# A change to a kernel

A Trainium2 kernel in Tile. Each change is traced through the code before it is run; then its result is given, and at the end why.

## The inputs

From the reference program:

~~~python
kernel_name = 'mk_conv_preact_d2_conv_nhwc32_825e79'
~~~

The reference program's inputs, by name, type and shape:

~~~text
x: float32 [16, 256, 32, 32]
L0_conv_pos_embedding: float32 [1, 1024, 256]
L0_conv_w_qkv: float32 [256, 384]
L0_conv_w_out: float32 [128, 256]
L0_conv_b_out: float32 [256]
L0_conv_w_ff1: float32 [256, 128]
L0_conv_b_ff1: float32 [128]
L0_conv_w_ff2: float32 [128, 256]
L0_conv_b_ff2: float32 [256]
L0_conv_g1: float32 [256]
L0_conv_beta1: float32 [256]
L0_conv_g2: float32 [256]
L0_conv_beta2: float32 [256]
L1_conv_rel_h: float32 [1, 256, 1, 32]
L1_conv_rel_w: float32 [1, 256, 32, 1]
L1_conv_gate_w: float32 [256, 256, 3]
L1_conv_gate_b: float32 [256]
L1_conv_in_proj_w: float32 [1024, 256]
L1_conv_conv_w: float32 [512, 1, 4]
L1_conv_conv_b: float32 [512]
L1_conv_x_proj_w: float32 [144, 512]
L1_conv_dt_proj_w: float32 [512, 16]
L1_conv_dt_proj_b: float32 [512]
L1_conv_A_log: float32 [512, 64]
L1_conv_D: float32 [512]
L1_conv_out_proj_w: float32 [256, 512]
~~~

## The kernel

This version passes the check below.

~~~python
from contextlib import ExitStack
from functools import partial
from itertools import chain, cycle
import concourse.bass as bass
import concourse.tile as tile
from concourse import mybir
from concourse._compat import with_exitstack
from concourse.bass import ds, ts
from concourse.masks import make_identity
F32 = mybir.dt.float32
BF16 = mybir.dt.bfloat16
AF = mybir.ActivationFunctionType
ALU = mybir.AluOpType
AX = mybir.AxisListType
PSUM = bass.MemoryType.PSUM
DRAM = bass.MemoryType.DRAM
P = 128
C = 256
KC = C // P
L = 1024
HL = 512
NG = 16
HEADS, DH = 4, 32
INNER = HEADS * DH
NJ = L // P
DI = 512
ND = DI // P
NS = 64
RANK = 16
CONV = 4
TB = 512
NT = L // TB
SLOTS = 16
UNITS = ND * NT * 4 * 8
_COLS = {}
_n = 0
for _name, _w in (
    ("b_out", KC), ("b_ff2", KC), ("g1", KC), ("beta1", KC), ("g2", KC), ("beta2", KC),
    ("b_ff1", 1), ("conv_b", ND), ("dt_b", ND), ("D", ND),
    ("conv_w", ND * CONV), ("rel_h", KC * 32), ("rel_w", KC * 32), ("A_log", ND * NS),
):
    _COLS[_name] = (_n, _w)
    _n += _w
NV = _n
@with_exitstack
def attention_then_scan_kernel(
    ctx: ExitStack,
    tc: tile.TileContext,
    x: bass.AP,
    pos: bass.AP,
    w_qk: bass.AP,
    w_v: bass.AP,
    w_out: bass.AP,
    w_ff1: bass.AP,
    w_ff2: bass.AP,
    w_gate: bass.AP,
    w_in: bass.AP,
    w_x: bass.AP,
    w_dt: bass.AP,
    w_o: bass.AP,
    gate_bias: bass.AP,
    vecs: bass.AP,
    out: bass.AP,
):
    nc = tc.nc
    B = x.shape[0]
    def pool(name, bufs, **kw):
        return ctx.enter_context(tc.tile_pool(name=name, bufs=bufs, **kw))
    const = pool("const", 1)
    wts = pool("wts", 1)
    wide = pool("wide", 10)
    half = pool("half", 4)
    ptp = pool("ptp", 4)
    small = pool("small", 2)
    dutp = pool("dutp", 7)
    blk = pool("blk", 2)
    hst = pool("hst", 1)
    dram = pool("dram", 2, space=DRAM)
    dram1 = pool("dram1", 1, space=DRAM)
    aps = pool("aps", 4, space=PSUM)
    yps = pool("yps", 1, space=PSUM)
    accp = pool("accp", 1, space=PSUM)
    mm = pool("mm", 2, space=PSUM)
    alone = cycle((mm, aps, aps))
    beside = {"scan": False}
    def psum(name, dims=P):
        src = mm if beside["scan"] else next(alone)
        return src.tile([P, HL], F32, name=name, tag="mm" if src is mm else "a")[:dims]
    def work(name, n=L):
        return wide.tile([P, L + 2 + CONV], F32, name=name, tag="wide")[:, :n]
    def hwork(name):
        return half.tile([P, HL], F32, name=name, tag="half")
    def hs(h):
        return ts(h, HL)
    vec = const.tile([P, NV], F32, name="vec")
    nc.sync.dma_start(vec, vecs)
    def col(name, i=0, n=1):
        o, w = _COLS[name]
        assert i + n <= w
        return vec[:, o + i : o + i + n]
    gate_b = const.tile([1, C], F32, name="gate_b")
    nc.sync.dma_start(gate_b, gate_bias)
    one_row = const.tile([1, P], F32, name="one_row")
    nc.vector.memset(one_row, 1.0)
    ident = const.tile([P, P], F32, name="ident")
    make_identity(nc, ident)
    avg = const.tile([P, P], F32, name="avg")
    nc.vector.memset(avg, 1.0 / C)
    eps = const.tile([P, 1], F32, name="eps")
    nc.vector.memset(eps, 1e-5)
    cwh = const.tile([P, ND * CONV], F32, name="cwh")
    nc.vector.tensor_scalar(cwh, col("conv_w", 0, ND * CONV), 0.5, None, ALU.mult)
    cbh = const.tile([P, ND], F32, name="cbh")
    nc.vector.tensor_scalar(cbh, col("conv_b", 0, ND), 0.5, None, ALU.mult)
    a_neg = work("a_neg", ND * NS)
    nc.scalar.activation(a_neg, col("A_log", 0, ND * NS), AF.Exp)
    nc.vector.tensor_scalar(a_neg, a_neg, -1.0, None, ALU.mult)
    acol = const.tile([P, DI // 2], F32, name="acol")
    a2 = work("a2", 2 * P).rearrange("p (j n i) -> p j n i", j=2, i=2)
    for k in range(ND):
        ps = psum("acol_ps")[:, :64].rearrange("p (q s) -> p q s", q=4)
        nc.vector.memset(a2, 0.0)
        for j in range(2):
            nc.vector.tensor_copy(a2[:, j, :, j], a_neg[:, ts(k, NS)])
        for j in range(2):
            nc.tensor.matmul(
                ps, a2[:, j].rearrange("p n i -> p (n i)"),
                ident.rearrange("p (q j s) -> p q j s", q=4, j=2)[:, :, j],
                start=(j == 0), stop=(j == 1),
            )
        nc.scalar.copy(acol[:, ts(k, 64)].rearrange("p (q s) -> p q s", q=4), ps)
    pick = const.tile([P, 8, NS, 2], BF16, name="pick")
    for e in range(2):
        some = ident[ds(64 * e, 48), ds(64 * e, 48)].rearrange("p (r j i) -> p r i j", r=3, j=2)
        one = work("one", 16).rearrange("p (i j) -> p i j", j=2)[ds(64 * e, 48)]
        nc.vector.tensor_tensor(one, some[:, 0], some[:, 1], ALU.add)
        nc.vector.tensor_tensor(one, one, some[:, 2], ALU.add)
        nc.vector.tensor_copy(
            pick[ds(64 * e, 48)], one.unsqueeze(2).to_broadcast([48, 8, NS, 2])
        )
    par = const.tile([P, 2], F32, name="par")
    for j in range(2):
        nc.vector.tensor_reduce(par[:, j : j + 1], ident[:, j:P:2], AX.X, ALU.add)
    turn = const.tile([P, 4, 2, 16], F32, name="turn")
    grid = ident.rearrange("p (m e j) -> p e j m", e=4, j=2)
    for e in range(4):
        nc.vector.tensor_copy(turn[:, e], grid[:, e])
    ones = dram1.tile([1, L], F32, name="ones", tag="ones")
    t = work("ones_s")[:1]
    nc.vector.memset(t, 1.0)
    nc.sync.dma_start(ones, t)
    rel = dram1.tile([C, L], F32, name="rel", tag="rel")
    for k in range(KC):
        t = work("rel_s").rearrange("p (i j) -> p i j", j=32)
        rh = col("rel_h", 32 * k, 32).unsqueeze(1).to_broadcast([P, 32, 32])
        rw = col("rel_w", 32 * k, 32).unsqueeze(2).to_broadcast([P, 32, 32])
        nc.vector.tensor_copy(t, rh)
        nc.vector.tensor_tensor(t, t, rw, ALU.add)
        nc.sync.dma_start(rel[ts(k, P), :], t)
    def weights(*specs):
        w = wts.tile([P, 4672], F32, name="w", tag="w")
        at, views, fetches = 0, [], []
        for src, k in specs:
            n = src.shape[-1]
            if k == 0:
                v = w[: src.shape[0], at : at + n]
                at += n
            else:
                v = w[:, at : at + k * n].rearrange("p (k e) -> p k e", k=k)
                src = src.rearrange("(k p) e -> p k e", p=P)
                at += k * n
            views.append(v)
            fetches.append(partial(nc.sync.dma_start, v, src))
        return views, fetches
    def along(steps, fetches):
        for share in steps:
            if fetches:
                fetches.pop(0)()
            yield share
        assert not fetches
    def grouped(ap):
        return ap.rearrange("p (h g t) -> p h g t", g=NG, t=2)
    def over_group(s):
        return s.unsqueeze(1).unsqueeze(3).to_broadcast([P, L // (2 * NG), NG, 2])
    def group_norm(src, dst):
        def sum_of(part, s, k):
            view = part.rearrange("p (h g t) -> p g h t", g=NG, t=2)
            nc.vector.tensor_reduce(s[:, k, :], view, AX.XY, ALU.add)
        def mean_of(s, name):
            m = psum(f"{name}_ps")[:, :NG]
            for k in range(KC):
                nc.tensor.matmul(m, avg, s[:, k, :], start=(k == 0), stop=(k == KC - 1))
            return m
        per = C / (C * L / NG)
        s = small.tile([P, KC, NG], F32, name="gn_s", tag="gn_s")
        sum_of(src[0], s, 0)
        yield 1.2
        sum_of(src[1], s, 1)
        m = mean_of(s, "gn_m")
        yield 1.2
        s = small.tile([P, KC, NG], F32, name="gn_q", tag="gn_s")
        qs = []
        nc.vector.tensor_scalar(m, m, per, None, ALU.mult)
        for k in range(KC):
            nc.vector.tensor_tensor(grouped(dst[k]), grouped(src[k]), over_group(m), ALU.subtract)
            q = work("gn_sq")
            nc.scalar.activation(q, dst[k], AF.Square)
            qs.append(q)
            yield 1.2
        sum_of(qs[0], s, 0)
        yield 1.2
        sum_of(qs[1], s, 1)
        del qs, q
        v = mean_of(s, "gn_v")
        yield 1.2
        nc.scalar.activation(v, v, AF.Ln, bias=eps, scale=per)
        nc.scalar.activation(v, v, AF.Exp, scale=-0.5)
        yield 1.5
        for k in range(KC):
            nc.vector.tensor_tensor(grouped(dst[k]), grouped(dst[k]), over_group(v), ALU.mult)
            yield 1.2
    def layer_norm(src, dst, g, b):
        def mean_of(parts, name):
            m = psum(name)
            for k in range(KC):
                nc.tensor.matmul(m, avg, parts[k], start=(k == 0), stop=(k == KC - 1))
            return m
        def centre(h, m):
            qs = []
            for k in range(KC):
                d = dst[k][:, hs(h)]
                nc.vector.tensor_tensor(d, src[k][:, hs(h)], m, ALU.subtract)
                q = hwork("ln_sq")
                nc.scalar.activation(q, d, AF.Square)
                qs.append(q)
            return qs
        m = mean_of([t[:, hs(0)] for t in src], "ln_m")
        yield 1
        q0 = centre(0, m)
        m = mean_of([t[:, hs(1)] for t in src], "ln_m")
        yield 1.2
        q1 = centre(1, m)
        vs = [mean_of(q0, "ln_v")]
        yield 1.2
        vs.append(mean_of(q1, "ln_v"))
        yield 1
        for v in vs:
            nc.scalar.activation(v, v, AF.Ln, bias=eps)
        for v in vs:
            nc.scalar.activation(v, v, AF.Exp, scale=-0.5)
        yield 2
        for h in range(2):
            for k in range(KC):
                d = dst[k][:, hs(h)]
                nc.vector.tensor_tensor(d, d, vs[h], ALU.mult)
                nc.scalar.activation(d, d, AF.Identity, bias=col(b, k), scale=col(g, k))
            yield 1.2
    state = [dict() for _ in range(B)]
    def fetch(to, src, k):
        t = work("xs")
        nc.sync.dma_start(t, src[ts(k, P), :])
        to.append(t)
    def fetches(to, src, n=KC):
        return [partial(fetch, to, src, k) for k in range(n)]
    def first_norm(b):
        xs, tok = [], []
        kept = state[b]["kept"] = dram.tile([C, L], F32, name="kept", tag="kept")
        if "x" in state[b]:
            xs = state[b].pop("x")
        else:
            for go in fetches(xs, x[b]):
                go()
            yield 0.7
        gn = [work("gn") for _ in range(KC)]
        yield from along(group_norm(xs, gn), fetches(tok, pos))
        for k in range(KC):
            nc.vector.tensor_tensor(tok[k], tok[k], gn[k], ALU.add)
            nc.sync.dma_start(kept[ts(k, P), :], tok[k])
            yield 1.4
    def attention_layer(b):
        (wqk_s, wv_s, wout_s, wff1_s, wff2_s), bring = weights(
            (w_qk, KC), (w_v, KC), (w_out, 1), (w_ff1, KC), (w_ff2, 1)
        )
        kept = state[b]["kept"]
        if "tok" not in state[b]:
            for go in fetches(state[b].setdefault("tok", []), kept):
                go()
            yield 1
        tok = state[b].pop("tok")
        xn = [work("xn") for _ in range(KC)]
        yield from along(layer_norm(tok, xn, "g1", "beta1"), bring)
        vv = []
        for g in range(2):
            t = work("vv").rearrange("p (j h e) -> p j h e", j=NJ // 2, h=HEADS)
            nc.vector.memset(t[:, :, :, DH:], 1.0)
            ps = psum("v_ps").rearrange("p (j e) -> p j e", j=NJ // 2)
            for j in range(NJ // 2):
                for k in range(KC):
                    nc.tensor.matmul(
                        ps[:, j, :], xn[k][:, ts(g * (NJ // 2) + j, P)], wv_s[:, k, :],
                        start=(k == 0), stop=(k == KC - 1),
                    )
            nc.scalar.copy(t[:, :, :, :DH], ps.rearrange("p j (h d) -> p j h d", h=HEADS))
            vv.append(t)
            yield 1
        def query_key(pair):
            qa, ka = work("qa"), work("ka")
            for e in range(2):
                nc.sync.dma_start(ka[2 * DH * e + DH : 2 * DH * e + DH + 1], ones)
            for hf in range(2):
                ps = psum("qk_ps")
                for k in range(KC):
                    nc.tensor.matmul(
                        ps, wqk_s[:, k, ts(pair, P)], xn[k][:, hs(hf)],
                        start=(k == 0), stop=(k == KC - 1),
                    )
                for e in range(2):
                    o = 2 * DH * e
                    nc.scalar.activation(
                        qa[o : o + DH, hs(hf)], ps[o : o + DH], AF.Copy, scale=DH**-0.5
                    )
                    nc.scalar.copy(ka[o : o + DH, hs(hf)], ps[o + DH : o + 2 * DH])
                    yield 1
            return qa, ka
        ao = sums = None
        av = None
        def evacuate(pair, hf, e):
            h, o = 2 * pair + e, 2 * DH * e
            nc.scalar.copy(ao[ts(h, DH), hs(hf)], av[o : o + DH])
            nc.scalar.copy(sums[ts(h, DH), hs(hf)], av[o + DH : o + 2 * DH])
        for pair in range(HEADS // 2):
            qa, ka = yield from query_key(pair)
            mx = small.tile([P, 2, NJ, 2], F32, name="mx", tag="mx")
            waiting = []
            def maxima():
                for s, e, c, hf in waiting:
                    nc.vector.tensor_reduce(mx[:, e, c, hf : hf + 1], s, AX.X, ALU.max)
                waiting.clear()
            for c in range(NJ):
                for hf in range(2):
                    maxima()
                    for e in range(2):
                        r = ds(2 * DH * e, DH)
                        s = psum("s_ps")
                        nc.tensor.matmul(s, qa[r, ts(c, P)], ka[r, hs(hf)], start=True, stop=True)
                        waiting.append((s, e, c, hf))
                    yield 1.1
            maxima()
            neg = small.tile([P, 2, NJ], F32, name="neg", tag="neg")
            nc.vector.tensor_reduce(neg, mx, AX.X, ALU.max, negate=True)
            for e in range(2):
                o = 2 * DH * e + DH
                for hf in range(2):
                    row = psum("row_ps", 1)
                    for c in range(NJ // 2):
                        i = hf * (NJ // 2) + c
                        nc.tensor.matmul(
                            row[:, ts(c, P)], neg[:, e, i : i + 1], ident, start=True, stop=True
                        )
                    nc.scalar.copy(qa[o : o + 1, hs(hf)], row)
                yield 1.2
            if pair == 0:
                ao, sums = work("ao"), work("sums")
            for hf in range(2):
                pts = []
                def values(j):
                    for e in range(2):
                        nc.tensor.matmul(
                            av[ts(e, 2 * DH)],
                            vv[j // (NJ // 2)][:, j % (NJ // 2), 2 * pair + e, :], pts[e],
                            start=(j == 0), stop=(j == NJ - 1),
                        )
                    pts.clear()
                for j in range(NJ):
                    scores = []
                    for e in range(2):
                        r = ds(2 * DH * e, DH + 1)
                        s = psum("st_ps")
                        nc.tensor.matmul(s, ka[r, ts(j, P)], qa[r, hs(hf)], start=True, stop=True)
                        scores.append(s)
                    if j == 1:
                        av = accp.tile([P, HL], F32, name="av", tag="av")
                    if pts:
                        values(j - 1)
                    for s in scores:
                        pt = ptp.tile([P, HL], F32, name="pt", tag="pt")
                        nc.scalar.activation(pt, s, AF.Exp)
                        pts.append(pt)
                    if j == 0 and hf == 1:
                        evacuate(pair, 0, 1)
                    yield 1.5
                values(NJ - 1)
                evacuate(pair, hf, 0)
                yield 1
            evacuate(pair, 1, 1)
            yield 1
        den = dram.tile([2, HEADS, L], F32, name="den", tag="den")
        nc.sync.dma_start(den[0], sums[::DH, :])
        few = small.tile([P, HEADS * L // P], F32, name="few", tag="few")
        rows = [den[i].rearrange("h (p c) -> (h p) c", c=HEADS * L // P) for i in range(2)]
        yield 0.6
        nc.sync.dma_start(few, rows[0])
        yield 0.6
        tok = []
        for go in fetches(tok, kept):
            go()
            yield 0.8
        yield 0.8
        nc.vector.reciprocal(few, few)
        yield 0.6
        nc.sync.dma_start(rows[1], few)
        yield 0.6
        for h in range(HEADS):
            nc.sync.dma_start(sums[ts(h, DH)], den[1, h : h + 1].partition_broadcast(DH))
            if h % 2 == 1:
                yield 0.8
        yield 0.8
        yield 0.8
        outs = []
        for hf in range(2):
            nc.vector.tensor_tensor(ao[:, hs(hf)], ao[:, hs(hf)], sums[:, hs(hf)], ALU.mult)
            for k in range(KC):
                for i, ps in outs:
                    if i == k:
                        t = tok[k][:, hs(0)]
                        nc.vector.scalar_tensor_tensor(t, ps, col("b_out", k), t, ALU.add, ALU.add)
            outs.clear()
            for k in range(KC):
                ps = psum("o_ps")
                nc.tensor.matmul(ps, wout_s[:, 0, ts(k, P)], ao[:, hs(hf)], start=True, stop=True)
                outs.append((k, ps))
            yield 1.5
        for k, ps in outs:
            t = tok[k][:, hs(1)]
            nc.vector.scalar_tensor_tensor(t, ps, col("b_out", k), t, ALU.add, ALU.add)
        del outs, ps
        yield 1.2
        xs = []
        xn = [work("xn2") for _ in range(KC)]
        yield from along(layer_norm(tok, xn, "g2", "beta2"), fetches(xs, x[b]))
        hdn = work("hdn")
        f1 = []
        for hf in range(2):
            nc.vector.tensor_tensor(xs[hf], xs[hf], tok[hf], ALU.add)
            ps = psum("f1_ps")
            for k in range(KC):
                nc.tensor.matmul(
                    ps, wff1_s[:, k, :], xn[k][:, hs(hf)], start=(k == 0), stop=(k == KC - 1)
                )
            f1.append(ps)
            yield 1.5
        for hf in range(2):
            nc.scalar.activation(hdn[:, hs(hf)], f1[hf], AF.Gelu, bias=col("b_ff1"))
        yield 2
        outs = []
        for hf in range(3):
            for k, ps in enumerate(outs):
                t = xs[k][:, hs(hf - 1)]
                nc.vector.scalar_tensor_tensor(t, ps, col("b_ff2", k), t, ALU.add, ALU.add)
            outs = []
            for k in range(KC if hf < 2 else 0):
                ps = psum("f2_ps")
                nc.tensor.matmul(ps, wff2_s[:, 0, ts(k, P)], hdn[:, hs(hf)], start=True, stop=True)
                outs.append(ps)
            yield 1.2
        state[b]["xs"] = xs
        state[b]["xr"] = dram.tile([C, L], F32, name="xr", tag="xr")
    def scan_inputs(b):
        st = state[b]
        (win_s, wg_s, wx_s, wdt_s), bring = weights(
            (w_in, KC), (w_gate.rearrange("c t o -> c (t o)"), KC), (w_x, ND), (w_dt, 0)
        )
        wg_s = wg_s.rearrange("p k (t o) -> p k t o", t=3)
        xs = st.pop("xs")
        xp = [work("xp", L + 2) for _ in range(KC)]
        body = [t[:, 1 : L + 1] for t in xp]
        for t in xp:
            nc.vector.memset(t[:, 0:1], 0.0)
            nc.vector.memset(t[:, L + 1 : L + 2], 0.0)
        rels = []
        yield from along(
            group_norm(xs, body),
            [partial(nc.sync.dma_start, st["xr"][ts(k, P), :], xs[k]) for k in range(KC)]
            + fetches(rels, rel) + bring,
        )
        del xs
        for k in range(KC):
            nc.vector.tensor_tensor(body[k], body[k], rels[k], ALU.add)
            yield 1.4
        del rels
        zs = dram.tile([DI, L], F32, name="zs", tag="zs")
        ready = []
        def finish_z():
            for d, hf, z, t, ps in ready:
                nc.vector.scalar_tensor_tensor(z[:, hs(hf)], t, 1.0, ps, ALU.add, ALU.mult)
                if hf == 1:
                    nc.sync.dma_start(zs[ts(d, P), :], z)
            ready.clear()
        for d in range(ND):
            z = work("z")
            for hf in range(2):
                finish_z()
                ps = psum("z_ps")
                for k in range(KC):
                    nc.tensor.matmul(
                        ps, win_s[:, k, ds(DI + d * P, P)], body[k][:, hs(hf)],
                        start=(k == 0), stop=(k == KC - 1),
                    )
                t = hwork("z_t")
                nc.scalar.activation(t, ps, AF.Tanh, scale=0.5)
                ready.append((d, hf, z, t, ps))
                yield 1
        del z, t, ps
        us, ups = [], []
        ud = dram.tile([DI, L], F32, name="ud", tag="ud")
        gs = dram.tile([C, L], F32, name="gs", tag="gs")
        def project(d, hf):
            if hf == 0:
                ups.append(work("up", L + CONV - 1))
                nc.vector.memset(ups[d][:, : CONV - 1], 0.0)
                us.append(work("u"))
            ps = psum("u_ps")
            for k in range(KC):
                nc.tensor.matmul(
                    ps, win_s[:, k, ts(d, P)], body[k][:, hs(hf)],
                    start=(k == 0), stop=(k == KC - 1),
                )
            last = d * CONV + CONV - 1
            nc.scalar.copy(ups[d][:, ds(CONV - 1 + hf * HL, HL)], ps)
            nc.scalar.activation(
                us[d][:, hs(hf)], ps, AF.Identity,
                bias=cbh[:, d : d + 1], scale=cwh[:, last : last + 1],
            )
        def tap(d, t):
            i = d * CONV + t
            u = us[d]
            nc.vector.scalar_tensor_tensor(
                u, ups[d][:, t : t + L], cwh[:, i : i + 1], u, ALU.mult, ALU.add
            )
        gates = {}
        def gate(o, hf, q):
            if (hf, q) == (0, 0):
                gates["g"] = work("g")
            if q == 0:
                gates["ps"] = psum("g_ps")
            g, ps = gates["g"], gates["ps"]
            first = o * HL + hf * 2 + q
            for i in range(3 * KC):
                k, t = divmod(i, 3)
                nc.tensor.matmul(
                    ps[:, ts(q, C)], xp[k][:, ds(first + t, P, 4)], wg_s[:, k, t, :],
                    start=(i == 0), stop=False,
                )
            nc.tensor.matmul(ps[:, ts(q, C)], one_row, gate_b, start=False, stop=True)
            if q == 1:
                nc.scalar.activation(g[:, hs(hf)], ps, AF.Tanh, scale=0.5)
                if hf == 1:
                    nc.sync.dma_start(gs[ts(o, P), :], g)
        finish_z()
        project(0, 0)
        yield 1
        project(0, 1)
        yield 1
        for d in range(ND):
            for t in range(2):
                tap(d, t)
                if d + 1 < ND:
                    project(d + 1, t)
                yield 1.6
            tap(d, 2)
            nc.scalar.activation(ups[d][:, :L], us[d], AF.Tanh)
            gate(d // 2, d % 2, 0)
            yield 1.6
            nc.vector.scalar_tensor_tensor(us[d], ups[d][:, :L], 1.0, us[d], ALU.add, ALU.mult)
            ups[d] = None
            nc.sync.dma_start(ud[ts(d, P), :], us[d])
            gate(d // 2, d % 2, 1)
            yield 1.6
        gates.clear()
        del xp, body
        dt, bc = work("dt"), work("bc")
        for hf in range(2):
            for dst, lo, n in ((dt, 0, RANK), (bc, RANK, 2 * NS)):
                ps = psum("x_ps", n)
                for d in range(ND):
                    nc.tensor.matmul(
                        ps, wx_s[:, d, lo : lo + n], us[d][:, hs(hf)],
                        start=(d == 0), stop=(d == ND - 1),
                    )
                nc.scalar.copy(dst[:n, hs(hf)], ps)
                yield 1.6
        rows = dram.tile([2 * NS, L], F32, name="rows", tag="rows")
        nc.sync.dma_start(rows, bc)
        dps = dram.tile([ND * 3 * P, L], BF16, name="dps", tag="dps")
        dus = dram.tile([ND * NT * P, TB], F32, name="dus", tag="dus")
        dpv = dps.rearrange("(k q e p x) t -> k p e q x t", k=ND, q=4, e=2, p=3)
        duv = dus.rearrange("(k t d) c -> k d t c", k=ND, t=NT)
        def begin(d, hf):
            ps = psum("d_ps")
            nc.tensor.matmul(ps, wdt_s[:, ts(d, P)], dt[:RANK, hs(hf)], start=True, stop=True)
            e = hwork("sp_e")
            nc.scalar.activation(e, ps, AF.Abs, bias=col("dt_b", d))
            nc.scalar.activation(e, e, AF.Exp, scale=-1.0)
            return ps, e
        def more(d, ps, e):
            s = hwork("sp_s")
            nc.scalar.activation(s, e, AF.Copy, bias=1.0)
            nc.scalar.activation(ps, ps, AF.Relu, bias=col("dt_b", d))
            return ps, e, s
        def rest(ps, e, s):
            nc.vector.scalar_tensor_tensor(ps, s, 1.0, ps, ALU.subtract, ALU.subtract)
            nc.vector.tensor_tensor(ps, ps, e, ALU.subtract)
        items = [begin(0, 0)]
        yield 1
        for d in range(ND):
            items = [more(d, *items[0]), begin(d, 1)]
            yield 1
            items[1] = more(d, *items[1])
            rest(*items[0])
            yield 1.4
            rest(*items[1])
            for ps, e, s in items:
                nc.scalar.activation(s, s, AF.Ln)
            yield 1.7
            pc = [ptp.tile([P, L], BF16, name="pc", tag="pt") for _ in range(3)]
            for hf, (ps, e, s) in enumerate(items):
                nc.vector.tensor_tensor(ps, s, ps, ALU.subtract)
                nc.scalar.copy(pc[0][:, hs(hf)], ps)
            yield 1.4
            du = work("du")
            for hf, (ps, e, s) in enumerate(items):
                nc.vector.tensor_tensor(du[:, hs(hf)], us[d][:, hs(hf)], ps, ALU.mult)
            nc.sync.dma_start(duv[d], du.rearrange("d (t c) -> d t c", t=NT))
            yield 1.4
            for hf, (ps, e, s) in enumerate(items):
                nc.vector.tensor_tensor(ps, ps, pc[0][:, hs(hf)], ALU.subtract)
                nc.scalar.copy(pc[1][:, hs(hf)], ps)
            yield 1.4
            for hf, (ps, e, s) in enumerate(items):
                nc.vector.tensor_tensor(pc[2][:, hs(hf)], ps, pc[1][:, hs(hf)], ALU.subtract)
            items, ps, e, s = [], None, None, None
            for p in range(3):
                for e in range(2):
                    nc.sync.dma_start(dpv[d, p, e], pc[p][e:P:2])
            if d + 1 < ND:
                items = [begin(d + 1, 0)]
            yield 1.4
        st.update(zs=zs, gs=gs, ud=ud, rows=rows, dps=dps, dus=dus)
        st["ys"] = dram.tile([DI, L], F32, name="ys", tag="ys")
        yield 1
    GATE = 26.6
    def gate_and_store(b):
        st = state[b]
        (wo_s,), bring = weights((w_o, ND))
        ys, us, zs, gs, xs = [], [], [], [], []
        come = [
            partial(fetch, to, st[name], d)
            for d in range(ND) for to, name in ((ys, "ys"), (us, "ud"), (zs, "zs"))
        ]
        come.insert(1, bring[0])
        for go in come[:4]:
            go()
            yield 0.7
        come = come[4:] + [
            partial(fetch, to, st[name], k) for k in range(KC) for to, name in ((gs, "gs"), (xs, "xr"))
        ]
        for d in range(ND):
            come.pop(0)()
            nc.vector.scalar_tensor_tensor(us[d], us[d], col("D", d), ys[d], ALU.mult, ALU.add)
            ys[d] = None
            yield 1.3
            come.pop(0)()
            nc.vector.tensor_tensor(us[d], us[d], zs[d], ALU.mult)
            zs[d] = None
            yield 1.3
            if d + 1 < ND:
                come.pop(0)()
                yield 0.7
        if b + 2 < B:
            come += fetches(state[b + 2].setdefault("tok", []), state[b + 2]["kept"])
        ready = []
        def finish():
            for o, hf, ps in ready:
                nc.vector.scalar_tensor_tensor(ps, gs[o][:, hs(hf)], 1.0, ps, ALU.add, ALU.mult)
                t = xs[o][:, hs(hf)]
                nc.vector.scalar_tensor_tensor(t, ps, 0.25, t, ALU.mult, ALU.add)
                if hf == 1:
                    nc.sync.dma_start(out[b, ts(o, P), :], xs[o])
            ready.clear()
        for o in range(KC):
            for hf in range(2):
                ps = psum("m_ps")
                for q in range(2):
                    first = o * HL + hf * 2 + q
                    for d in range(ND):
                        nc.tensor.matmul(
                            ps[:, ts(q, C)], us[d][:, ds(first, P, 4)], wo_s[:, d, :],
                            start=(d == 0), stop=(d == ND - 1),
                        )
                    if q == 0:
                        finish()
                    if come:
                        come.pop(0)()
                    yield 1.1
                ready.append((o, hf, ps))
        finish()
        del ps
        yield 1
        st.clear()
    units = [
        (b, t, k, q, i)
        for b in range(B) for t in range(NT) for k in range(ND) for q in range(4) for i in range(8)
    ]
    blocks, loaded, decays = {}, {}, {}
    now = {}
    def load(n):
        b, t, k, q, i = units[n]
        st = state[b]
        if (k, q, i) == (0, 0, 0):
            bt = blk.tile([P, TB], F32, name="bt", tag="bt")
            ct = blk.tile([P, TB], F32, name="ct", tag="ct")
            for v, lo in ((bt, 0), (ct, NS)):
                src = st["rows"][lo : lo + NS, ts(t, TB)]
                nc.sync.dma_start(v, src.unsqueeze(1).to_broadcast([NS, 2, TB]))
            blocks[b, t] = {"bt": bt, "ct": ct}
        if i == 0:
            pieces = blk.tile([P, TB], BF16, name="pieces", tag="pieces")
            for e in range(2):
                src = st["dps"][ds(((k * 4 + q) * 2 + e) * 48, 48), ts(t, TB)]
                nc.sync.dma_start(pieces[ds(64 * e, 48)], src)
            blocks[b, t, k, q] = pieces
        du = dutp.tile([P, 2, TB], F32, name="dub", tag="dub")
        src = st["dus"][ts(k * NT + t, P)].rearrange(
            "(q j i e) c -> q i j (e c)", q=4, j=2, i=8
        )[q, i]
        nc.sync.dma_start(
            du.rearrange("p e c -> p (e c)"),
            src.unsqueeze(0).to_broadcast([NS, 2, 2 * TB]),
        )
        loaded[n] = du
    def inputs(n):
        b, t = units[n][:2]
        for e in range(2):
            v = loaded[n][:, e, :]
            nc.gpsimd.tensor_tensor(v, v, blocks[b, t]["bt"], ALU.mult)
    def decay(n):
        b, t, k, q, i = units[n]
        pieces = blocks[b, t, k, q]
        decays[n] = [aps.tile([P, TB], F32, name="a", tag="a") for _ in range(2)]
        for e in (1, 0):
            a, r = decays[n][e], ds(64 * e, 48)
            w = pick[r, i].rearrange("p n j -> p (n j)")
            nc.tensor.matmul(a, w, pieces[r], start=True, stop=True)
        for e, a in enumerate(decays[n]):
            at = 64 * k + 16 * q + 2 * i + e
            nc.scalar.activation(a, a, AF.Exp, scale=acol[:, at : at + 1])
    def scan(n, e):
        b, t, k, q, i = units[n]
        if (i, e) == (0, 0):
            if (t, k, q) == (0, 0, 0):
                now["last"] = blk.tile([P, DI // 2], F32, name="last", tag="last")
            now["h", q % 2] = hst.tile([P, SLOTS, TB], F32, name=f"h{q % 2}", tag=f"h{q % 2}")
        at = 64 * k + 16 * q + 2 * i + e
        first = now["last"][:, at : at + 1] if t else 0.0
        nc.vector.tensor_tensor_scan(
            now["h", q % 2][:, 2 * i + e, :], decays[n][e], loaded[n][:, e, :], first,
            ALU.mult, ALU.add,
        )
        if e == 1:
            del decays[n], loaded[n]
    def spread_c(b, t):
        if t == 0:
            now["cd"] = hst.tile([P, TB // 16, P], F32, name="cd", tag="cd")
            nc.gpsimd.memset(now["cd"], 0.0)
        ct = blocks[b, t]["ct"].rearrange("p (a c e) -> p a c e", c=4, e=4)
        for c in range(4):
            for j in range(2):
                nc.scalar.activation(
                    now["cd"][:, :, 40 * c + j : 40 * c + j + 7 : 2], ct[:, :, c],
                    AF.Identity, scale=par[:, j : j + 1],
                )
    def outputs(b, t, k, q):
        if (k, q) == (0, 0):
            now["yb"] = yps.tile([P, HL], F32, name="yb", tag="yb")
            nc.vector.memset(now["yb"][:, 256:], 0.0)
        cd, yb, hbuf = now["cd"], now["yb"], now["h", q % 2]
        out4 = yb[:, 256:].rearrange("p (j a m e) -> p a e j m", a=2, j=2, e=4)
        if t == 0:
            nc.scalar.copy(now["last"][:, ds(64 * k + 16 * q, 16)], hbuf[:, :, TB - 1])
        for half in range(2):
            for s in range(4):
                for c in range(4):
                    for g in range(4):
                        at = 128 * s + 64 * half + 16 * g + 4 * c
                        nc.tensor.matmul(
                            yb[ts(g, 32), ts(s, 64)],
                            cd[:, at // 16, ts(c, 32)], hbuf[:, :, at : at + 4],
                            start=(c == 0), stop=(c == 3),
                        )
                if s == 1:
                    yield
            y2 = blk.tile([P, 256], F32, name="y2", tag="y2")
            nc.scalar.copy(y2, yb[:, :256])
            yield
            for e in range(4):
                for s in range(4):
                    nc.tensor.matmul(
                        out4[32 * s : 32 * s + 16, half, e],
                        y2[:, 64 * s + e : 64 * s + 64 : 4], turn[:, e],
                        start=True, stop=True,
                    )
            if half == 0:
                yield
        yo = blk.tile([P, 256], F32, name="yo", tag="yo")
        nc.scalar.copy(yo, yb[:, 256:])
        yield
        to = state[b]["ys"][ds(k * P + 32 * q, 32), ts(t, TB)].rearrange(
            "(j i) (s c) -> s i j c", j=2, s=4
        )
        for s in range(4):
            nc.sync.dma_start(
                to[s], yo[32 * s : 32 * s + 16].rearrange("p (j c) -> p j c", j=2)
            )
    def prepare(b):
        return chain(first_norm(b), attention_layer(b), scan_inputs(b))
    steps = sum(prepare(0))
    AHEAD, LEAD = 6, 4
    beside["scan"] = True
    for n in range(AHEAD):
        load(n)
    for n in range(LEAD):
        inputs(n)
    for n in range(2):
        decay(n)
    running = []
    side, rate, due = iter(()), 0.0, 0.0
    for n, (b, t, k, q, i) in enumerate(units):
        at = n % UNITS
        if at == 0:
            parts = [prepare(b + 1)] if b + 1 < B else []
            total = steps * len(parts)
            if b > 0:
                parts = [first_norm(b + 1), gate_and_store(b - 1), attention_layer(b + 1), scan_inputs(b + 1)]
                if b + 1 == B:
                    parts = parts[1:2]
                total += GATE
            side = chain(*parts)
            rate, due = total / (UNITS - AHEAD - 3), 0.0
        if at == UNITS - AHEAD:
            for _ in side:
                pass
            if b + 2 < B:
                for go in fetches(state[b + 2].setdefault("x", []), x[b + 2]):
                    go()
        if n + AHEAD < len(units):
            load(n + AHEAD)
        if n + LEAD < len(units):
            inputs(n + LEAD)
        scan(n, 0)
        scan(n, 1)
        if n + 2 < len(units):
            decay(n + 2)
        if at >= (1 if b + 1 < B else 8):
            due += rate
            while due > 0.0:
                due -= next(side, 1e9)
        for g in list(running):
            if next(g, g) is g:
                running.remove(g)
        if i == 0 and n > 0:
            g = outputs(*units[n - 1][:4])
            next(g)
            running.append(g)
        if (k, q, i) == (0, 0, 6):
            spread_c(b, t)
    for g in running:
        for _ in g:
            pass
    for _ in outputs(*units[-1][:4]):
        pass
    beside["scan"] = False
    for _ in gate_and_store(B - 1):
        pass
    last = {}
    order = mybir.DependencyInfo(mybir.DependencyClass.NoSync, mybir.DependencyReason.DATA)
    queues = (
        mybir.EngineType.PE, mybir.EngineType.Activation,
        mybir.EngineType.DVE, mybir.EngineType.Pool,
    )
    for ins in list(nc.cur_bb.bb.instructions):
        if ins.engine in queues:
            if ins.engine in last:
                tc.add_manual_dep(ins, last[ins.engine], order, reason="program order")
            last[ins.engine] = ins.name
def kernel(**inputs):
    import numpy as np
    import concourse.bacc as bacc
    from concourse.bass_utils import run_bass_kernel_spmd
    a0 = {k[8:]: np.asarray(v) for k, v in inputs.items() if k.startswith("L0_conv_")}
    a1 = {k[8:]: np.asarray(v) for k, v in inputs.items() if k.startswith("L1_conv_")}
    x = np.asarray(inputs["x"])
    B = x.shape[0]
    def by_part(v, k):
        return v.reshape(k, P, -1).transpose(1, 0, 2).reshape(P, -1)
    qkv = a0["w_qkv"].reshape(C, 3, HEADS, DH)
    parts = {
        "b_out": by_part(a0["b_out"], KC), "b_ff2": by_part(a0["b_ff2"], KC),
        "g1": by_part(a0["g1"], KC), "beta1": by_part(a0["beta1"], KC),
        "g2": by_part(a0["g2"], KC), "beta2": by_part(a0["beta2"], KC),
        "b_ff1": by_part(a0["b_ff1"], 1),
        "conv_b": by_part(a1["conv_b"], ND), "dt_b": by_part(a1["dt_proj_b"], ND),
        "D": by_part(a1["D"], ND), "conv_w": by_part(a1["conv_w"], ND),
        "rel_h": by_part(a1["rel_h"], KC), "rel_w": by_part(a1["rel_w"], KC),
        "A_log": by_part(a1["A_log"], ND),
    }
    arrays = {
        "x": x.reshape(B, C, L),
        "pos": a0["pos_embedding"][0].T,
        "w_qk": qkv[:, :2].transpose(0, 2, 1, 3).reshape(C, 2 * INNER),
        "w_v": qkv[:, 2].reshape(C, INNER),
        "w_out": a0["w_out"],
        "w_ff1": a0["w_ff1"],
        "w_ff2": a0["w_ff2"],
        "w_gate": a1["gate_w"].transpose(1, 2, 0),
        "w_in": a1["in_proj_w"].T,
        "w_x": a1["x_proj_w"].T,
        "w_dt": a1["dt_proj_w"].T,
        "w_o": a1["out_proj_w"].T,
        "gate_bias": a1["gate_b"][None],
        "vecs": np.concatenate([parts[n] for n in _COLS], axis=1),
    }
    arrays = {f"in_{k}_dram": np.ascontiguousarray(v) for k, v in arrays.items()}
    nc = bacc.Bacc("TRN2", target_bir_lowering=False, num_devices=1)
    args = [
        nc.dram_tensor(k, v.shape, mybir.dt.from_np(v.dtype), kind="ExternalInput").ap()
        for k, v in arrays.items()
    ]
    args.append(nc.dram_tensor("out_0_dram", (B, C, L), F32, kind="ExternalOutput").ap())
    with tile.TileContext(nc) as tc:
        attention_then_scan_kernel(tc, *args)
    r = run_bass_kernel_spmd(nc, [arrays], core_ids=[0])
    return r.results[0]["out_0_dram"].reshape(x.shape)
~~~

## The check

Each version is built for the chip and then run in the instruction-level simulator with its race detector on. The run must end, and the outputs must be finite and agree with the reference within bounds. A version can fail by a data race, a semaphore race, a deadlock, NaN or inf, wrong values, a read of memory that it has not written, or a refusal by the build. The simulator fills memory that was never written with NaN and refuses most reads of bytes that still belong to an earlier tile. Tile gives a tile its slot at its first write; tiles of one tag take their slots in the order in which the code first writes them, while other ready work may be reordered; a deadlock over slots is found when the kernel is built. The race detector takes semaphore waits and drains, with what follows from them, as order. Queue order serves between TensorE's matmuls and transposes, except in the row-tile case below; on another engine it does not order a compute instruction's write after an earlier compute instruction's read, whatever the distance. It also counts as data races, when nothing orders them, two engines on one PSUM bank and 32-partition quadrant, reads included; two matmuls from different row tiles of one tiling mode into one bank and quadrant; and two Pool instructions in which different Q7 cores both read or both write the same 16 partitions, the cores being counted from each operand's start partition. A wait on an engine's compute instruction covers its earlier compute instructions. Most reads of SBUF or PSUM bytes last written under another tensor's name are refused, padding included.

## Change 1, to the kernel above

~~~diff
--- before.py
+++ after.py
@@ -92,8 +92,9 @@
         return half.tile([P, HL], F32, name=name, tag="half")
     def hs(h):
         return ts(h, HL)
-    vec = const.tile([P, NV], F32, name="vec")
-    nc.sync.dma_start(vec, vecs)
+    NC = NV - ND * NS
+    vec = const.tile([P, NC], F32, name="vec")
+    nc.sync.dma_start(vec, vecs[:, :NC])
     def col(name, i=0, n=1):
         o, w = _COLS[name]
         assert i + n <= w
@@ -113,7 +114,8 @@
     cbh = const.tile([P, ND], F32, name="cbh")
     nc.vector.tensor_scalar(cbh, col("conv_b", 0, ND), 0.5, None, ALU.mult)
     a_neg = work("a_neg", ND * NS)
-    nc.scalar.activation(a_neg, col("A_log", 0, ND * NS), AF.Exp)
+    nc.sync.dma_start(a_neg, vecs[:, NC:])
+    nc.scalar.activation(a_neg, a_neg, AF.Exp)
     nc.vector.tensor_scalar(a_neg, a_neg, -1.0, None, ALU.mult)
     acol = const.tile([P, DI // 2], F32, name="acol")
     a2 = work("a2", 2 * P).rearrange("p (j n i) -> p j n i", j=2, i=2)
@@ -281,6 +283,13 @@
         (wqk_s, wv_s, wout_s, wff1_s, wff2_s), bring = weights(
             (w_qk, KC), (w_v, KC), (w_out, 1), (w_ff1, KC), (w_ff2, 1)
         )
+        def bring_qk():
+            for k in range(KC):
+                src = w_qk[ts(k, P), :].rearrange("p (h s e) -> s p h e", h=HEADS, s=2)
+                for i in range(2):
+                    to = wqk_s[:, k, ts(i, P)].rearrange("p (h e) -> p h e", h=HEADS)
+                    nc.sync.dma_start(to, src[i])
+        bring[0] = bring_qk
         kept = state[b]["kept"]
         if "tok" not in state[b]:
             for go in fetches(state[b].setdefault("tok", []), kept):
@@ -289,6 +298,66 @@
         tok = state[b].pop("tok")
         xn = [work("xn") for _ in range(KC)]
         yield from along(layer_norm(tok, xn, "g1", "beta1"), bring)
+        q4, k4 = work("q4"), work("k4")
+        qas, kas = [], []
+        def spaced(to, src, pair):
+            t = work("sp")
+            for e in range(2):
+                nc.sync.dma_start(t[ds(2 * DH * e, DH)], src[ts(2 * pair + e, DH)])
+            to.append(t)
+        for i, (t, scale) in enumerate(((q4, DH**-0.5), (k4, 1.0))):
+            for hf in range(2):
+                ps = psum("qk_ps")
+                for k in range(KC):
+                    nc.tensor.matmul(
+                        ps, wqk_s[:, k, ts(i, P)], xn[k][:, hs(hf)], start=(k == 0), stop=(k == KC - 1)
+                    )
+                nc.scalar.activation(t[:, hs(hf)], ps, AF.Copy, scale=scale)
+                yield 1
+        mx = hst.tile([P, HEADS, NJ, 4], F32, name="mx", tag="mx")
+        waiting = []
+        def maxima():
+            for s, g, c, kq in waiting:
+                nc.vector.tensor_reduce(
+                    mx[:, ts(g, 2), c, kq], s.rearrange("p (h t) -> p h t", h=2), AX.X, ALU.max
+                )
+            waiting.clear()
+        to_space = [
+            partial(spaced, to, src, pair)
+            for pair in range(HEADS // 2) for to, src in ((qas, q4), (kas, k4))
+        ]
+        for c in range(NJ):
+            for kq in range(4):
+                maxima()
+                for g in range(2):
+                    waiting.append((psum("s_ps"), g, c, kq))
+                for h in range(HEADS):
+                    r = ts(h, DH)
+                    nc.tensor.matmul(
+                        waiting[h // 2][0][:, ts(h % 2, 256)], q4[r, ts(c, P)],
+                        k4[r, ts(kq, 256)], start=True, stop=True,
+                    )
+                if c == 0:
+                    to_space.pop(0)()
+                elif c < 3 and kq % 2 == 0:
+                    pair, e = divmod(2 * (c - 1) + kq // 2, 2)
+                    o = 2 * DH * e + DH
+                    nc.sync.dma_start(kas[pair][o : o + 1], ones)
+                yield 1.1
+        maxima()
+        del q4, k4, to_space
+        neg = small.tile([P, HEADS * NJ], F32, name="neg", tag="neg")
+        nc.vector.tensor_reduce(neg, mx.rearrange("p h c k -> p (h c) k"), AX.X, ALU.max, negate=True)
+        ps = psum("neg_ps", HEADS * NJ)[:, :P]
+        nc.tensor.matmul(ps, neg, ident, start=True, stop=True)
+        yield 1.2
+        negt = small.tile([P, P], F32, name="negt", tag="negt")[: HEADS * NJ]
+        nc.scalar.copy(negt, ps)
+        for h in range(HEADS):
+            pair, e = divmod(h, 2)
+            o = 2 * DH * e + DH
+            nc.sync.dma_start(qas[pair][o : o + 1], negt[ts(h, NJ)])
+        yield 0.7
         vv = []
         for g in range(2):
             t = work("vv").rearrange("p (j h e) -> p j h e", j=NJ // 2, h=HEADS)
@@ -303,25 +372,6 @@
             nc.scalar.copy(t[:, :, :, :DH], ps.rearrange("p j (h d) -> p j h d", h=HEADS))
             vv.append(t)
             yield 1
-        def query_key(pair):
-            qa, ka = work("qa"), work("ka")
-            for e in range(2):
-                nc.sync.dma_start(ka[2 * DH * e + DH : 2 * DH * e + DH + 1], ones)
-            for hf in range(2):
-                ps = psum("qk_ps")
-                for k in range(KC):
-                    nc.tensor.matmul(
-                        ps, wqk_s[:, k, ts(pair, P)], xn[k][:, hs(hf)],
-                        start=(k == 0), stop=(k == KC - 1),
-                    )
-                for e in range(2):
-                    o = 2 * DH * e
-                    nc.scalar.activation(
-                        qa[o : o + DH, hs(hf)], ps[o : o + DH], AF.Copy, scale=DH**-0.5
-                    )
-                    nc.scalar.copy(ka[o : o + DH, hs(hf)], ps[o + DH : o + 2 * DH])
-                    yield 1
-            return qa, ka
         ao = sums = None
         av = None
         def evacuate(pair, hf, e):
@@ -329,36 +379,7 @@
             nc.scalar.copy(ao[ts(h, DH), hs(hf)], av[o : o + DH])
             nc.scalar.copy(sums[ts(h, DH), hs(hf)], av[o + DH : o + 2 * DH])
         for pair in range(HEADS // 2):
-            qa, ka = yield from query_key(pair)
-            mx = small.tile([P, 2, NJ, 2], F32, name="mx", tag="mx")
-            waiting = []
-            def maxima():
-                for s, e, c, hf in waiting:
-                    nc.vector.tensor_reduce(mx[:, e, c, hf : hf + 1], s, AX.X, ALU.max)
-                waiting.clear()
-            for c in range(NJ):
-                for hf in range(2):
-                    maxima()
-                    for e in range(2):
-                        r = ds(2 * DH * e, DH)
-                        s = psum("s_ps")
-                        nc.tensor.matmul(s, qa[r, ts(c, P)], ka[r, hs(hf)], start=True, stop=True)
-                        waiting.append((s, e, c, hf))
-                    yield 1.1
-            maxima()
-            neg = small.tile([P, 2, NJ], F32, name="neg", tag="neg")
-            nc.vector.tensor_reduce(neg, mx, AX.X, ALU.max, negate=True)
-            for e in range(2):
-                o = 2 * DH * e + DH
-                for hf in range(2):
-                    row = psum("row_ps", 1)
-                    for c in range(NJ // 2):
-                        i = hf * (NJ // 2) + c
-                        nc.tensor.matmul(
-                            row[:, ts(c, P)], neg[:, e, i : i + 1], ident, start=True, stop=True
-                        )
-                    nc.scalar.copy(qa[o : o + 1, hs(hf)], row)
-                yield 1.2
+            qa, ka = qas[pair], kas[pair]
             if pair == 0:
                 ao, sums = work("ao"), work("sums")
             for hf in range(2):
~~~

### Trace

1. The diff, hunk by hunk.
- `vec` shrinks from `NV` to `NC = NV - ND*NS` columns (const pool).
- `A_log` is now DMAed into `a_neg` (tag `wide`), and the Exp runs in place.
- `bring_qk` replaces the first weight fetch and permutes the columns of `w_qk` inside `wqk_s`.
- New block: `q4`, `k4`, four `sp` tiles (tag `wide`, 10 slots), `mx` in `hst`, `s_ps` tiles of one PSUM bank each holding two heads, `neg` [P,32], `negt` [32,128], and DMAs into row 32 or 96 of `qas`.
- Removed: `query_key`, and the per-pair score, maxima and row code. `qa, ka` now come from the lists.

2. `vec`. The widths are 12 for the six KC columns, 1 for `b_ff1`, 4+4+4 for conv_b, dt_b and D, 16 for conv_w, 64+64 for rel, and 256 for A_log. So NV = 425 and NC = 169. A_log is the last entry, at offset 169. The only `col("A_log")` call is gone, and `vecs[:, NC:]` is [128,256], the shape of `a_neg`. The DMA writes `a_neg` before the Exp reads it. This closes.

3. SBUF space, since the total is near 208 KiB (about 212,800 B), with tiles rounded to 32 B.
- Before: const 8032, wide 10*4128 = 41280, half 8192, ptp 8192, small 2*(128+128+64+128) = 896, dutp 28672, blk 16384, hst 65536+16384 = 81920, wts 18688. The sum is 212256.
- After: vec 1728 to 704 is -1024. small becomes 2*(128+128+512+128) = 1792, +896. hst gains `mx` at 4*8*4*4 = 512.
- The new total is 212640, leaving about 200 B. It fits.

4. Weights. Host columns of `w_qk` are (head, q/k, 32). `"p (h s e) -> s p h e"` gives `src[0]` = all q and `src[1]` = all k, each [128,4,32], written to `wqk_s[:, k, 0:128]` and `[128:256]`. With k = 0 and 1, all 512 columns of the view are written. `bring[0]` is replaced in place, so `along` still empties its five entries. `q4` therefore holds head h on partitions 32h..32h+31, scaled by DH**-0.5; `k4` likewise, scaled by 1. The last dimension of each DMA is contiguous. Correct.

5. Could the ten `wide` slots deadlock? Live at c = 0: xn 2, q4, k4, then sp 4, making 8; `tok` is dead after `layer_norm`. Even counting it, the total is 10. `vv` adds 2 after the last reads of q4 and k4, so again 8 live. After xn dies, ao and sums bring it back to 8. The refetched `tok` comes after the last reads of qa and ka. No cycle.

6. `to_space` pops in the order qas0, kas0, qas1, kas1 at c = 0, kq = 0..3. Ones rows: c=1,kq=0 gives `divmod(0,2)` = (0,0); c=1,kq=2 gives (0,1); c=2,kq=0 gives (1,0); c=2,kq=2 gives (1,1). All four rows are written, after their tiles exist. `spaced` moves partitions 32(2*pair+e) to 64e, 1024 columns of which q4 and k4 have written all. The later matmuls read rows 64e..64e+32 only, so rows above stay unread.

7. The maximum path. `mx[:, ts(g,2), c, kq]` is [128,2], and the reduce of `s` as (h=2, t=256) gives [128,2]. For g=0..1, c=0..7, kq=0..3 all 128 entries are written. `neg` is [128,32] with column 8h+c. `matmul(ps, neg, ident)` gives row 8h+c holding the negated maxima of queries 128c..128c+127, so `negt[ts(h, NJ)]` flattened is 1024 queries in order. It lands on row 64e+32 of `qas[pair]`. Source and destination both hold 1024 elements. Values are right, given intact scores.

8. PSUM slots of `waiting`. On each trip `maxima()` reads the previous two tiles, then two `psum("s_ps")` are named. h=0 makes the first write of tile 0 and h=2 that of tile 1. With `mm` of 2 buffers beside the scan, the reduces of the earlier pair have been issued before these writes, so no slot cycle.

9. Which PE rows do these matmuls use? `r = ts(h, DH)` gives partitions 0-31, 32-63, 64-95, 96-127, all legal 32-row tile starts. `q4[r, ts(c, P)]` is [32,128] stationary and `k4[r, ts(kq, 256)]` is [32,256] moving. So the four matmuls are in one tiling mode (32 rows, 128 columns) at row tiles 0, 32, 64, 96.

10. Where do they write? The output is `waiting[h // 2][0][:, ts(h % 2, 256)]`.
- c=0, kq=0: h=0 writes tile 0, columns 0-255, from row tile 0. h=1 writes tile 0, columns 256-511, from row tile 32. h=2 and h=3 do the same in tile 1 from row tiles 64 and 96.
- A tile is 512 fp32 = 2048 B = one bank, so h=0 and h=1 share a bank. Both outputs cover 128 partitions, so all four quadrants are shared.
- c=4, kq=2 and c=7, kq=3 have the same pairing.

11. Is the pair h=0, h=1 ordered by anything? The next TensorE instruction after h=0 is h=1. Both use q4 and k4 already waited for, and nothing on another engine lies between them: the first reader is the reduce of the next `maxima()`. Queue order is not accepted between different row tiles of one tiling mode in one bank and quadrant. The Trainium skill's PSUM page says different row tiles may not access one bank at the same time, and that two such writes into one bank and quadrant raise a collision or give silently wrong sums; it leaves the synchronisation to software. Disjoint columns do not help, since the rule goes by bank and quadrant. The Tile layer gives two TensorE writes within one tensor queue order only.

12. Comparison with the removed code: `s = psum("s_ps")` was inside the `e` loop, so row tiles 0 and 64 each had their own bank. `st_ps` still does so for r of 33 rows, and `decay` uses one `aps` tile per e. The new packing is the only one that mixes row tiles within a bank. `qk_ps` and `neg_ps` contract over 128 rows.

13. Accumulation bits: `start=True` on h=1 clears the bank's bits, not its data, and h=0 has no later accumulating matmul. So numerically nothing is lost when the two run in sequence; the fault is the unordered access alone.

14. Weighing. Space, slots, shapes, weight permutation and the maxima transposition all close. Step 10's pair is present on every trip, first in `prepare(0)` before any output exists, on every schedule. The forecast is a reported data race: a PSUM bank conflict between the h=0 and h=1 matmuls (and h=2 with h=3) of the score loop.

Verdict before the run: it fails with a data race (chance of passing: 4 in 100).

### Result

The version failed with a data race.

~~~text
PsumBankConflict: PSUM bank conflict (core 0): PE WRITE(s_ps_289) and the earlier PE WRITE(s_ps_289) both use PSUM bank 3, partitions 0-31, and nothing orders them: the earlier instruction is PE instruction #29 and engine PE is only synchronized with PE instructions through #26. PSUM collision: two Tensor Engine matmuls from different row tiles (stationary operands at SBUF partitions 0 and 32, tiling mode 32x128) write the same PSUM bank quadrant (partitions 0-127 and 0-127) without ordering. The PE array runs different row tiles of one tiling mode concurrently; on trn2 this is NRT error 1004 (PSUM_COLLISION) at 4 or more fp32 columns per matmul and silently wrong sums at 1-2 columns.
Prior Instruction I-291 :  PE Matmult wait:S[Activation_49]>=24 out=[dt.float32@s_ps_289_set:[[512, 128], [1, 256]]] in=[dt.float32@k4_271_set:[[1030, 32], [1, 256]], dt.float32@q4_270_set:[[1030, 32], [1, 128]]] start_tensor_calc=True stop_tensor_calc=True tile_size=(32, 128) tile_position=(0, 0) 
Current Instruction I-292 :  PE Matmult out=[dt.float32@s_ps_289_set+256:[[512, 128], [1, 256]]] in=[dt.float32@k4_271_set+32960:[[1030, 32], [1, 256]], dt.float32@q4_270_set+32960:[[1030, 32], [1, 128]]] start_tensor_calc=True stop_tensor_calc=True tile_size=(32, 128) tile_position=(32, 0)  update:S[PE_49]+=2
~~~

## Trying a fix

Steps 10 and 11 found it: I-291 (h=0, tile_position (0, 0)) and I-292 (h=1, position (32, 0), offset +256) share s_ps_289, bank 3. Each bank needs one row tile; giving each head 512 keys achieves that within `mm`'s two buffers.

~~~diff
--- before.py
+++ after.py
@@ -315,11 +315,9 @@
                 nc.scalar.activation(t[:, hs(hf)], ps, AF.Copy, scale=scale)
                 yield 1
-        mx = hst.tile([P, HEADS, NJ, 4], F32, name="mx", tag="mx")
+        mx = hst.tile([P, HEADS, NJ, 2], F32, name="mx", tag="mx")
         waiting = []
         def maxima():
-            for s, g, c, kq in waiting:
-                nc.vector.tensor_reduce(
-                    mx[:, ts(g, 2), c, kq], s.rearrange("p (h t) -> p h t", h=2), AX.X, ALU.max
-                )
+            for s, h, c, hf in waiting:
+                nc.vector.tensor_reduce(mx[:, h, c, hf : hf + 1], s, AX.X, ALU.max)
             waiting.clear()
         to_space = [
@@ -330,11 +328,11 @@
             for kq in range(4):
                 maxima()
-                for g in range(2):
-                    waiting.append((psum("s_ps"), g, c, kq))
-                for h in range(HEADS):
+                g, hf = divmod(kq, 2)
+                for e in range(2):
+                    h = 2 * g + e
                     r = ts(h, DH)
+                    waiting.append((psum("s_ps"), h, c, hf))
                     nc.tensor.matmul(
-                        waiting[h // 2][0][:, ts(h % 2, 256)], q4[r, ts(c, P)],
-                        k4[r, ts(kq, 256)], start=True, stop=True,
+                        waiting[e][0], q4[r, ts(c, P)], k4[r, hs(hf)], start=True, stop=True
                     )
                 if c == 0:
~~~

Each score tile now receives one matmul from one row tile; reuse of its bank waits for the reduce. The trips remain 8 * 4, with two tiles each, and cover all 4 * 8 * 2 entries of `mx`, which shrinks to 256 bytes per partition. The final reduce still gives [128, 32]. The spacing transfers and yields stay unchanged. The remaining risk is a fault after instruction I-292 that the first stop hid, such as in the `negt` transfers. Chance of passing: 87 in 100.

The patched version passed the check.

The pass confirms that one row tile per score tile closes the race, and that nothing hidden behind it fails this check; the patched version was not run on a chip. The patch cures the fault and adds no order. It gives up the packing of four row tiles into each trip's two banks: a trip now issues two matmuls. "Each bank needs one row tile" is too strict for the check, which accepts different quadrants or an order. No other place needs mending.

## Why change 1 failed

What decides the case is the rule on the Trainium skill's PSUM page: different row tiles of one mode need ordering within a bank and quadrant, and software must supply it. The removed loop called `psum("s_ps")` for each `e`, so each row tile had its own bank. On a chip the failing version risks the status error, its matmuls being far wider than two columns. The patch also meets the vendor's stricter wording, which bars different row tiles from one bank at once.

The trace in hindsight. The forecast on the change was right, and steps 9 to 11 decided it. The failing build reached simulation, which settles the space and slot doubts of steps 3 and 5. That run stopped at the conflict, so it did not test the values argued in steps 4, 6 and 7. The patched version keeps the weight permutation, the spacing transfers and the `negt` rows, and its pass bears those out; step 7's reduce passed in its new form, one head and 512 keys at a time.

To carry over. When small-K matmuls are packed so that several outputs share a PSUM tile, list each one's row tile, bank and output quadrants; different row tiles of one tiling mode in one bank and quadrant need an order, and disjoint columns do not supply it.
